# A change to a kernel

A Trainium2 kernel in raw Bass. Each change is traced through the code before it is run; then its result is given, and at the end why.

## The inputs

From the reference program:

~~~python
kernel_name = 'mk_seq_postln_d1_jaxref_r4_b56138'
_drawn_inputs = setup_inputs
def setup_inputs(seed: int=0):
    np.random.seed(seed)
    _w = jnp.asarray
    def _L0_attn_setup():
        import jax, jax.numpy as jnp
        import numpy as np
        import math
        D_MODEL = 512
        NUM_HEADS = 16
        HEAD_DIM = D_MODEL // NUM_HEADS
        key = jax.random.key(seed)
        k_x, k_wqkv, k_bqkv, k_wo, k_bo = jax.random.split(key, 5)
        B, S = (2, 512)
        scale = 1.0 / math.sqrt(D_MODEL)
        return {'x': jax.random.normal(k_x, (B, S, D_MODEL), dtype=jnp.float32), 'w_qkv': jax.random.normal(k_wqkv, (3 * D_MODEL, D_MODEL), dtype=jnp.float32) * scale, 'b_qkv': jax.random.normal(k_bqkv, (3 * D_MODEL,), dtype=jnp.float32) * 0.01, 'w_out': jax.random.normal(k_wo, (D_MODEL, D_MODEL), dtype=jnp.float32) * scale, 'b_out': jax.random.normal(k_bo, (D_MODEL,), dtype=jnp.float32) * 0.01}
    _L0_attn_in = _L0_attn_setup()
    def _L0_ffn_setup():
        import jax, jax.numpy as jnp
        import numpy as np
        ZERO_POINT = 128.0
        def _dequant(wq, scale):
            return (wq.astype(jnp.float32) - ZERO_POINT) * scale[:, None]
        key = jax.random.key(seed)
        ks = jax.random.split(key, 7)
        H, I = (512, 2048)
        B, S = (2, 512)
        hidden_state = jax.random.normal(ks[0], (B, S, H), dtype=jnp.float32)
        gate_w = jax.random.randint(ks[1], (I, H), 0, 64, dtype=jnp.int32)
        up_w = jax.random.randint(ks[2], (I, H), 0, 64, dtype=jnp.int32)
        down_w = jax.random.randint(ks[3], (H, I), 0, 64, dtype=jnp.int32)
        gate_scale = jax.random.uniform(ks[4], (I,), dtype=jnp.float32) * 0.02
        up_scale = jax.random.uniform(ks[5], (I,), dtype=jnp.float32) * 0.02
        down_scale = jax.random.uniform(ks[6], (H,), dtype=jnp.float32) * 0.02
        return {'hidden_state': hidden_state, 'gate_w': gate_w, 'gate_scale': gate_scale, 'up_w': up_w, 'up_scale': up_scale, 'down_w': down_w, 'down_scale': down_scale}
    _L0_ffn_in = _L0_ffn_setup()
    _d = {'L0_attn_x': _L0_attn_in['x'], 'L0_attn_w_qkv': _L0_attn_in['w_qkv'], 'L0_attn_b_qkv': _L0_attn_in['b_qkv'], 'L0_attn_w_out': _L0_attn_in['w_out'], 'L0_attn_b_out': _L0_attn_in['b_out'], 'L0_ffn_gate_w': _L0_ffn_in['gate_w'], 'L0_ffn_gate_scale': _L0_ffn_in['gate_scale'], 'L0_ffn_up_w': _L0_ffn_in['up_w'], 'L0_ffn_up_scale': _L0_ffn_in['up_scale'], 'L0_ffn_down_w': _L0_ffn_in['down_w'], 'L0_ffn_down_scale': _L0_ffn_in['down_scale']}
    _x0 = _d['L0_attn_x']
    _d['L0_attn_x'] = jax.random.normal(jax.random.fold_in(jax.random.key(seed), 1), (4, 512, 512), dtype=_x0.dtype)
    del _x0
    return _d
def setup_inputs(seed=0):
    import zlib
    import numpy as np
    out = dict(_drawn_inputs(seed))
    spreads = {}
    factors = {}
    for name, (base, spread) in spreads.items():
        noise = np.random.default_rng([zlib.crc32(name.encode()), seed]).standard_normal(out[name].shape)
        drawn = base * np.exp(spread * noise) if base else spread * noise
        out[name] = jnp.asarray(drawn.astype(out[name].dtype))
    for name, factor in factors.items():
        out[name] = (out[name] * factor).astype(out[name].dtype)
    return out
~~~

## The kernel

This version passes the check below. Parts that the changes do not touch are left out, as marked.

~~~python
import concourse.bass as bass
from concourse import mybir
from contextlib import ExitStack
from itertools import chain
def postln_block_kernel(nc: bass.Bass, x, w_qkv, b_qkv, w_out, b_out, gate_w, gate_scale, up_w, up_scale,
                        down_w, down_scale, out):
    F32, F32R, I32, U32 = mybir.dt.float32, mybir.dt.float32r, mybir.dt.int32, mybir.dt.uint32
    ALU, ACT = mybir.AluOpType, mybir.ActivationFunctionType
    P = 128
    B, S, D = x.shape
    HD = 32
    H = D // HD
    I = gate_w.shape[0]
    ND = D // P
    NT = S // P
    NI = I // P
    HG = P // HD
    NG = H // HG
    NE = 3 * D
    QH = NT // 2
# ... lines 21 to 28 stand in the diff
    EXACT = 4096
    FLOOR = -3.0e38
    TPR = 4
    NROUND = (NE + D) // (P * TPR)
    STACK = 3 * HD
    STACK_DMAS = 6 * 16
    def tasks_of(hf):
        pairs = [(hf, kb, heads, (QH * hf, QH * hf + 1)) for kb in range(QH * hf + 1) for heads in ((0, 1), (2, 3))]
        return pairs + [(hf, QH * hf + 1, tuple(range(HG)), (QH * hf + 1,))]
    TASKS = tasks_of(0) + tasks_of(1)
# ... lines 39 to 75 stand in the diff
            self.place = {job: before + n for n, job in enumerate(jobs)}
        def bank(self, *job):
            return self.place[job] % 2
        def done(self, *job):
            return self.batches * (PER_BATCH // 2) + self.place[job] // 2 + 1
        def before_it(self, *job):
            return None if self.place[job] < 2 else self.done(*job) - 1
    front_jobs = Jobs(0, FRONT, 0)
    def jobs_of(b, first, ahead):
        if first:
            return Jobs(0, batch_jobs(True, ahead), len(FRONT))
        return Jobs(b - 1, batch_jobs(False, ahead), len(FRONT) + IN_FIRST)
    def jobs_before(b):
        return Jobs(b - 1, batch_jobs(False, True), len(FRONT) + IN_FIRST - PER_BATCH)
    y1_dram = nc.dram_tensor("y1_scratch", (B * S, D), F32, kind="Internal").ap()
# ... lines 91 to 93 left out
    assert NI // TPR == B
# ... lines 95 to 106 left out
    HIDS = NT
    SHIFTS = 4
    TURNS = list(range(9)) + [("y", 0)] + list(range(9, 12)) + [("y", 2)] + list(range(12, NI))
# ... lines 110 to 117 stand in the diff
    with ctx:
        def sb(name, shape, dt=F32, where=ctx):
            return where.enter_context(nc.sbuf_tensor(name, shape, dt))
# ... lines 121 to 125 left out
        x_tok = sb("x_tok", [P, NT, D])
        xT_hi = sb("xT_hi", [P, ND, S], F32R)
        xT_lo = sb("xT_lo", [P, ND, S], F32R)
        z_tok = sb("z_tok", [P, NT, D])
# ... lines 130 to 140 left out
        wT_hi = sb("wT_hi", [P, ND, NE + D], F32R, att)
        wT_lo = sb("wT_lo", [P, ND, NE + D], F32R, att)
# ... lines 143 to 146 left out
        v_tok = sb("v_tok", [P, NT, D], F32, att)
        v_next = sb("v_next", [P, NT, D], F32, att)
        attT_hi = sb("attT_hi", [P, NG, S], F32R, att)
        attT_lo = sb("attT_lo", [P, NG, S], F32R, att)
# ... lines 151 to 193 left out
        bank = [ctx.enter_context(nc.psum_tensor(f"bank{i}", [P, 512], F32)) for i in range(8)]
# ... lines 195 to 209 left out
        pj_full = sem_pair("pj_full")
        pj_drained = sem_pair("pj_drained")
# ... lines 212 to 220 left out
        pv_full = sem("pv_full")
        v_placed = sem("v_placed")
        inv_kept = sem("inv_kept")
        att_hi_done = sem("att_hi_done")
        att_ready = sem("att_ready")
        z_done = sem("z_done")
        stat_done = sem("stat_done")
        mv_done = sem("mv_done")
        var_done = sem("var_done")
        rstd_done = sem("rstd_done")
        y1_done = sem("y1_done")
# ... lines 232 to 263 left out
        def wait_alone(eng, sem, value):
            value = eng.to_reg(value) if not isinstance(value, int) else value
            eng.wait_ge(consts_ready, 1)
            eng.wait_ge(sem, value)
# ... lines 268 to 294 left out
        def _(sp):
# ... lines 296 to 302 left out
            with nc.allow_non_contiguous_dma(reason="a bias per partition"):
                for j in range(HG):
                    sp.dma_start(bias_qk[j:P:HG, :],
                                 b_qkv[0:2 * D].rearrange("(c j d) -> j d c", j=HG, d=HD)[j]).then_inc(bias_loaded, 16)
            sp.dma_start(bias_v[:, :], b_qkv[2 * D:3 * D].partition_broadcast(P)).then_inc(bias_loaded, 16)
# ... lines 308 to 312 left out
            def stack(jobs, b, r):
                wait_alone(sp, pj_drained[jobs.bank("k", r)], jobs.done("k", r))
                if r >= 2:
                    wait_alone(sp, score_full, (b * NG + r - 1) * STEPS)
# ... lines 317 to 320 left out
            stack(front_jobs, 0, 0)
            stack(front_jobs, 0, 1)
            def store_y1(b):
                for t in range(NT):
                    wait_alone(sp, y1_done, b * NT + t + 1)
# ... lines 326 to 330 left out
            def batch(b, first, ahead):
                jobs = jobs_of(b, first, ahead)
                if not first:
                    wait_alone(sp, scanned, b * SCANS)
                if ahead:
                    sp.dma_start(x_tok[:, :, :], of_batch(x_v, b + 1)).then_inc(x_loaded, 16)
                else:
                    sp.wait_ge(y1_stored, 16 * NT)
                    sp.dma_start(x_tok[:, :, :], y1_v[0]).then_inc(x_loaded, 16)
                for g in range(NG):
                    if ("k", g + 2) in jobs.place:
                        stack(jobs, b, g + 2)
                    if g == 1:
# ... lines 344 to 356 stand in the diff
                batch(b, False, True)
            batch(B - 1, False, False)
            def load_piece(m):
# ... lines 360 to 364 left out
            sp.wait_ge(score_full, B * NG * STEPS)
# ... lines 366 to 371 left out
            sp.wait_ge(scanned, B * SCANS)
# ... lines 373 to 375 left out
            store_y1(B - 1)
            sp.wait_ge(y1_stored, 16 * B * NT)
# ... lines 378 to 389 left out
            with sp.Fori(1, B - 1) as b:
                ffn_batch(b, True)
            ffn_batch(B - 1, False)
            store_out(B - 1)
            sp.wait_ge(out_stored, 16 * B * NT)
        @block.gpsimd
        def _(pool):
# ... lines 397 to 403 left out
            nc.gpsimd.affine_select(out=causal[:, S - P:S], in_=causal[:, S - P:S], compare_op=ALU.is_ge, fill=FLOOR,
                                    base=0, pattern=[[-1, P]], channel_multiplier=1).then_inc(consts_ready, 1)
            pool.wait_ge(bias_loaded, 16 * (HG + 2))
# ... lines 407 to 446 stand in the diff
                pool.wait_ge(var2_done, B + t)
                nc.gpsimd.tensor_tensor(ln_rstd[:, t:t + 1], ln_var[:, t:t + 1], half_power[:, t:t + 1],
                                        ALU.pow).then_inc(rstd2_done, 1)
        @block.scalar
        def _(act):
            act.wait_ge(consts_ready, 1)
            nc.scalar.activation(ln_rstd[:, :], half_power[:, :], ACT.Exp).then_inc(pT_evicted[0], 1)
            with act.Fori(0, NROUND // 2) as r:
                for s in range(TPR):
                    act.wait_ge(w_full, r * TPR + s + 1)
                    nc.scalar.activation(by_row(wT_hi, r * (TPR * P) + s * P),
                                         w_bank[s][:, :].rearrange("p (c j d) -> p c j d", c=ND, j=HG),
                                         ACT.Copy).then_inc(w_hi_done, 1)
            act.wait_ge(bias_loaded, 16 * (HG + 2))
            def x_hi(jobs, c):
                act.wait_ge(pj_full[jobs.bank("x", c)], jobs.done("x", c))
                nc.scalar.activation(xT_hi[:, c, :], pj[jobs.bank("x", c)][:, :], ACT.Copy).then_inc(x_hi_done, 1)
            def qk_hi(jobs, b, kind, r):
                n = "qk".index(kind)
                act.wait_ge(pj_full[jobs.bank(kind, r)], jobs.done(kind, r))
# ... lines 467 to 470 left out
                                     bias=bias_qk[:, chunk:chunk + 1]).then_inc(qk_hi_done, 1)
            def exponential(b, v, r):
                g, qb, j = score_at(v, r)
# ... lines 474 to 485 stand in the diff
                    act.wait_ge(att_ready, b * NG + g)
                nc.scalar.activation(attT[:, :], pj[jobs.bank("r", g)][:, :], ACT.Copy).then_inc(inv_kept, 1)
            def att_hi(jobs, b, g):
                act.wait_ge(pj_drained[jobs.bank("r", g)], jobs.done("r", g))
                nc.scalar.activation(attT_hi[:, g, :], attT[:, :], ACT.Copy).then_inc(att_hi_done, 1)
            for c in range(ND):
                x_hi(front_jobs, c)
            for r in range(2):
                if r == 1:
                    with act.Fori(NROUND // 2, NROUND) as r2:
                        for s in range(TPR):
                            act.wait_ge(w_full, r2 * TPR + s + 1)
                            nc.scalar.activation(wT_hi[:, :, bass.ds(r2 * (TPR * P) + s * P, P)],
                                                 w_bank[s][:, :].rearrange("p (c e) -> p c e", c=ND),
                                                 ACT.Copy).then_inc(w_hi_done, 1)
                for n, kind in enumerate("qk"):
# ... lines 502 to 504 left out
                    qk_hi(front_jobs, 0, kind, r)
# ... lines 506 to 515 left out
            def batch(b, first, ahead):
                jobs, over = jobs_of(b, first, ahead), filled(first, ahead)
                for g in range(NG):
                    for s in range(STEPS):
                        v, r = 2 * g + s // PER_HALF, s % PER_HALF
                        at = g * STEPS + s
# ... lines 522 to 527 stand in the diff
                            exponential(b, v + 1, r - 1)
# ... lines 529 to 546 stand in the diff
                            scan(b, SCAN_STEPS.index(at))
                if not ahead:
                    keep_inverse(jobs, b, NG - 1)
                    att_hi(jobs, b, NG - 1)
                    for n in range(len(SCAN_STEPS), SCANS):
                        scan(b, n)
            batch(0, True, True)
            with act.Fori(1, B - 1) as b:
                batch(b, False, True)
            batch(B - 1, False, False)
            def evict_piece(n, weights):
                act.wait_ge(piece_full, n + 1)
                nc.scalar.activation(piece_place(PIECES[n], weights),
                                     piece_bank[n % 2][:, :].rearrange("p (c e) -> p c e", c=TPR),
                                     ACT.Copy).then_inc(piece_evicted(PIECES[n])[0], 1)
# ... lines 562 to 565 left out
            def hidden_hi(b, i):
                act.wait_ge(hid_done, b * NI + i + 1)
                nc.scalar.activation(hid_hi[:, i % HIDS, :], hid[:, i % 2, :], ACT.Copy).then_inc(hid_hi_done, 1)
            def y_hi(b):
                act.wait_ge(up_full, (b + 1) * NI)
                for c in range(ND):
                    act.wait_ge(yT_kept, b * ND + c + 1)
                    nc.scalar.activation(xT_hi[:, c, :], yT_next[:, c, :], ACT.Copy).then_inc(yT_hi_done, 1)
# ... lines 574 to 592 left out
            def ffn_batch(b, ahead):
                turns = turns_of(ahead)
                for n, i in enumerate(turns):
                    if isinstance(i, tuple):
                        for c in (i[1], i[1] + 1):
                            act.wait_ge(yT_full, (b - 1) * ND + c + 1)
                            nc.scalar.activation(yT_next[:, c, :], (gate_acc, up_acc)[c % 2][n % 2][:, :],
                                                 ACT.Copy).then_inc(yT_kept, 1)
# ... lines 601 to 609 left out
        def _(dve):
            nc.vector.memset(ln_stat[:, :, :], 0.0).then_inc(pT_evicted[1], 1)
            nc.vector.memset(ln_mv[:, :, :], 0.0).then_inc(d_done, 1)
            with dve.Fori(0, NROUND // 2) as r:
                for s in range(TPR):
                    first = r * (TPR * P) + s * P
                    dve.wait_ge(w_hi_done, r * TPR + s + 1)
                    nc.vector.tensor_tensor(by_row(wT_lo, first),
                                            w_bank[s][:, :].rearrange("p (c j d) -> p c j d", c=ND, j=HG),
                                            by_row(wT_hi, first).bitcast(F32), ALU.subtract).then_inc(w_free, 1)
            dve.wait_ge(bias_loaded, 16 * (HG + 2))
            dve.wait_ge(consts_ready, 1)
            def x_lo(jobs, count, c):
                dve.wait_ge(x_hi_done, count + c + 1)
                nc.vector.tensor_tensor(xT_lo[:, c, :], pj[jobs.bank("x", c)][:, :], xT_hi[:, c, :].bitcast(F32),
                                        ALU.subtract).then_inc(pj_drained[jobs.bank("x", c)], 1)
            def qk_lo(jobs, b, kind, r):
# ... lines 627 to 629 left out
                nc.vector.scalar_tensor_tensor(
                    out=(q_lo, k_lo)[n][:, :], in0=pj[jobs.bank(kind, r)][:, :], scalar=bias_qk[:, chunk:chunk + 1],
                    in1=(q_hi, k_hi)[n][:, :].bitcast(F32), op0=ALU.add,
                    op1=ALU.subtract).then_inc(pj_drained[jobs.bank(kind, r)], 1)
            def values(jobs, t):
                dve.wait_ge(pj_full[jobs.bank("v", t)], jobs.done("v", t))
                nc.vector.tensor_tensor(v_next[:, t, :], pj[jobs.bank("v", t)][:, :], bias_v[:, :],
                                        ALU.add).then_inc(pj_drained[jobs.bank("v", t)], 1)
# ... lines 638 to 649 left out
            def normalise(jobs, b, g):
                dve.wait_ge(inv_kept, b * NG + g + 1)
                dve.wait_ge(pv_full, b * NG + g + 1)
                nc.vector.tensor_tensor(attT[:, :], pv_acc[g % 2][:, :], attT[:, :], ALU.mult).then_inc(pj_drained[jobs.bank("r", g)], 1)
# ... lines 654 to 657 left out
            def variance(b, mv, var):
                dve.wait_ge(mv, (b + 1) * NT)
                nc.vector.tensor_scalar(ln_var[:, :], ln_mv[:, :, 1], EPS, None, ALU.add).then_inc(var, 1)
            def apply_norm(b, t, rstd, done):
                dve.wait_ge(rstd, b + 1)
                nc.vector.tensor_scalar(z_tok[:, t, :], z_tok[:, t, :], ln_mv[:, t, 0:1], ln_rstd[:, t:t + 1],
                                        ALU.subtract, ALU.mult).then_inc(done, 1)
# ... lines 665 to 668 left out
            with dve.Fori(NROUND // 2, NROUND) as r:
                for s in range(TPR):
                    col = bass.ds(r * (TPR * P) + s * P, P)
                    dve.wait_ge(w_hi_done, r * TPR + s + 1)
                    nc.vector.tensor_tensor(wT_lo[:, :, col], w_bank[s][:, :].rearrange("p (c e) -> p c e", c=ND),
                                            wT_hi[:, :, col].bitcast(F32), ALU.subtract).then_inc(w_free, 1)
# ... lines 675 to 680 left out
            def outputs(jobs, kind, b, t):
                dve.wait_ge(pj_full[jobs.bank(kind, t)], jobs.done(kind, t))
                if t == 0:
                    dve.wait_ge(res_ready, b + 1)
                nc.vector.tensor_tensor(z_tok[:, t, :], pj[jobs.bank(kind, t)][:, :], z_tok[:, t, :],
                                        ALU.add).then_inc(pj_drained[jobs.bank(kind, t)], 1)
            def output_statistics(jobs, kind, b, t):
                dve.wait_ge(pj_drained[jobs.bank(kind, t)], jobs.done(kind, t))
                statistics(b, t, stat_done, mv_done)
            def shift_piece(m):
                dve.wait_ge(fw_loaded[m % INTS], 16 * (m // INTS + 1))
                if m >= SHIFTS:
                    dve.wait_ge(piece_full, PIECES.index(WEIGHTS[m - SHIFTS]) + 1)
# ... lines 694 to 701 left out
            def batch(b, first, ahead):
                jobs, over = jobs_of(b, first, ahead), filled(first, ahead)
                for g in range(NG):
                    for s in range(STEPS):
                        v, r = 2 * g + s // PER_HALF, s % PER_HALF
                        at = g * STEPS + s
                        take(jobs, b, over.get(at, []))
                        if ahead or v + 1 < HALVES:
                            tile_max(b, v + 1, r)
                        if s in TASK_STEPS and TASK_STEPS.index(s) % 2 == 1:
# ... lines 712 to 730 stand in the diff
                    for m in range(SHIFTS):
                        shift_piece(m)
                    dve.wait_ge(scanned, B * SCANS)
                    nc.vector.tensor_reduce(scan_rows[:, :], scan_sums[:, :], mybir.AxisListType.X, ALU.max).then_inc(scan_rows_done, 1)
                    for t in range(NT):
                        outputs(jobs, "f", b, t)
                        output_statistics(jobs, "f", b, t)
            batch(0, True, True)
            with dve.Fori(1, B - 1) as b:
                batch(b, False, True)
            batch(B - 1, False, False)
# ... lines 742 to 749 left out
            def y_lo(b):
                for c in range(ND):
                    dve.wait_ge(yT_hi_done, b * ND + c + 1)
                    nc.vector.tensor_tensor(xT_lo[:, c, :], yT_next[:, c, :], xT_hi[:, c, :].bitcast(F32),
# ... lines 754 to 800 left out
            for t in range(NT):
# ... lines 802 to 805 left out
                if t > 0:
                    apply_norm(LAST + t - 1, t - 1, rstd2_done, out_done)
            apply_norm(LAST + NT - 1, NT - 1, rstd2_done, out_done)
        @block.tensor
        def _(pe):
            pe.wait_ge(consts_ready, 1)
            def transpose_weights(r):
                for s in range(TPR):
# ... lines 814 to 816 left out
                    for c in range(ND):
                        last = nc.tensor.transpose(w_bank[s][:, c * P:(c + 1) * P], w_stage[r][:, s, c * P:(c + 1) * P],
                                                   ident[:, :])
                    last.then_inc(w_full, 1)
            def bank_for(jobs, *job):
                if jobs.before_it(*job) is not None:
                    pe.wait_ge(pj_drained[jobs.bank(*job)], jobs.before_it(*job))
                return pj[jobs.bank(*job)]
            def transpose_x(jobs, b, c):
                if c == 0:
                    pe.wait_ge(x_loaded, b * 16 + 16)
# ... lines 828 to 850 stand in the diff
                for c in range(ND):
                    for n, (a, w) in enumerate(((xT_hi, wT_hi), (xT_hi, wT_lo), (xT_lo, wT_hi))):
                        last = nc.tensor.matmul(acc[:, :], a[:, c, tok], w[:, c, 2 * D:3 * D], start=c == 0 and n == 0,
                                                stop=c == ND - 1 and n == 2)
                        if c == ND - 1 and n == 2:
                            last.then_inc(pj_full[jobs.bank("v", t)], 1)
                        yield
# ... lines 858 to 867 left out
            def transpose_task(b, g, i):
# ... lines 869 to 876 left out
                for m, (j, qb) in enumerate(blocks):
                    last = nc.tensor.transpose(pT[n % 2][:, m * P:(m + 1) * P], probs[qb][:, j, kb * P:(kb + 1) * P],
                                               ident[:, :])
                last.then_inc(pT_full, 1)
            def weighted_values(jobs, first, b, g, m):
                if m == 0 and not (first and g < 2):
                    old, r = (jobs, g - 2) if g >= 2 else (jobs_before(b), g - 2 + NG)
                    pe.wait_ge(pj_drained[old.bank("r", r)], old.done("r", r))
                hf, kb, _, qbs = TASKS[PRODUCTS[m][0]]
                if g == 0 and kb == qbs[-1] or g == 0 and kb == QH * hf and m != 1:
                    pe.wait_ge(v_placed, b * NT + kb + 1)
                for i in PRODUCTS[m]:
                    n = g * BLOCKS + i
                    pe.wait_ge(pT_evicted[n % 2], b * (NG * BLOCKS // 2) + n // 2 + 2)
                q = slice(qbs[0] * P, (qbs[-1] + 1) * P)
                w = len(qbs) * P
                for j in range(HG):
                    i = next(i for i in PRODUCTS[m] if j in TASKS[i][2])
                    first_col = TASKS[i][2].index(j) * w
                    h = g * HG + j
                    last = nc.tensor.matmul(pv_acc[g % 2][j * HD:(j + 1) * HD, q], v_tok[:, kb, h * HD:(h + 1) * HD],
                                            probsT[:, (g * BLOCKS + i) % SLOTS, first_col:first_col + w],
                                            start=kb == 0, stop=kb == qbs[-1])
                if m == len(PRODUCTS) - 1:
                    last.then_inc(pv_full, 1)
            def transpose_inverse(jobs, b, g):
                acc = bank_for(jobs, "r", g)
                pe.wait_ge(inv_done, b * HALVES + 2 * g + 2)
                for qb in range(NT):
                    last = nc.tensor.transpose(acc[:, qb * P:(qb + 1) * P],
                                               inv_wide[:, qb, :, :].rearrange("p j d -> p (j d)"), ident[:, :])
                last.then_inc(pj_full[jobs.bank("r", g)], 1)
# ... lines 909 to 917 stand in the diff
            pe.wait_ge(w_free, NROUND * TPR)
# ... lines 919 to 925 stand in the diff
                    next(work)
            next(work, None)
            def project_out(jobs, kind, b, t):
                acc = bank_for(jobs, kind, t)
                tok = slice(t * P, (t + 1) * P)
                for c in range(NG):
                    if t == 0:
                        pe.wait_ge(att_ready, b * NG + c + 1)
                    for n, (a, w) in enumerate(((attT_hi, wT_hi), (attT_hi, wT_lo), (attT_lo, wT_hi))):
                        last = nc.tensor.matmul(acc[:, :], a[:, c, tok], w[:, c, NE:NE + D], start=c == 0 and n == 0,
                                                stop=c == NG - 1 and n == 2)
                        if c == NG - 1 and n == 2:
                            last.then_inc(pj_full[jobs.bank(kind, t)], 1)
                        yield
            def batch(b, first, ahead):
# ... lines 941 to 949 stand in the diff
                            scores(b, v + 1, r)
                        if s in TASK_STEPS:
# ... lines 952 to 968 stand in the diff
            batch(0, True, True)
            with pe.Fori(1, B - 1) as b:
                batch(b, False, True)
            batch(B - 1, False, False)
            def ffn(w_gate, w_up, w_down, form):
                last_jobs = jobs_of(B - 1, False, False)
                def transpose_y(b, c, acc):
                    if c == 0:
                        pe.wait_ge(y_loaded, b * 16)
                    for t in range(NT):
                        last = nc.tensor.transpose(acc[:, t * P:(t + 1) * P], x_tok[:, t, c * P:(c + 1) * P], ident[:, :])
                    return last
                def transpose_piece(n):
# ... lines 982 to 984 left out
                    acc = piece_bank[n % 2]
                    if piece[0] == "y":
                        transpose_y(1, piece[1], acc).then_inc(piece_full, 1)
                        return
                    m = WEIGHTS.index(piece)
                    pe.wait_ge(fw_shifted, m + 1)
                    for c in range(TPR):
                        last = nc.tensor.transpose(acc[:, c * P:(c + 1) * P], w_shift[:, m % SHIFTS, c * P:(c + 1) * P],
                                                   ident[:, :])
                    last.then_inc(piece_full, 1)
                def gate_up(b, i, n, arrived):
                    cols = slice(i * P, (i + 1) * P)
                    for kind, w, acc, full in (("g", w_gate, gate_acc, gate_full), ("u", w_up, up_acc, up_full)):
                        if isinstance(b, int) and b == 0:
                            pe.wait_ge(*piece_evicted((kind, i)))
                        for c in range(ND):
# ... lines 1001 to 1003 left out
                            last = nc.tensor.matmul(acc[n][:, :], w[:, c, cols], form(xT_lo[:, c, :]), start=False, stop=c == ND - 1)
                        last.then_inc(full, 1)
# ... lines 1006 to 1010 left out
                def down(b, i):
# ... lines 1012 to 1014 left out
                    for t in range(NT):
                        last = down_block(b, i, t)
                    last.then_inc(down_full, 1)
                for t in range(NT - 2, NT):
                    pe.wait_ge(pj_drained[last_jobs.bank("f", t)], last_jobs.done("f", t))
# ... lines 1020 to 1023 left out
                for i in range(NI):
                    if i >= 1:
                        pe.wait_ge(hid_done, i)
                    gate_up(0, i, 0, lambda c: pe.wait_ge(pj_drained[last_jobs.bank("x", c)], last_jobs.done("x", c)))
# ... lines 1028 to 1038 left out
                def ffn_batch(b, ahead):
                    turns = turns_of(ahead)
                    for n, i in enumerate(turns):
                        if n >= 2:
                            before = turns[n - 2]
                            if isinstance(before, tuple):
                                pe.wait_ge(yT_kept, b * ND + before[1] + 2)
                            else:
                                pe.wait_ge(hid_done, b * NI + before + 1)
# ... lines 1048 to 1064 left out
                for t in range(NT):
                    for i in range(NI - 1 if t < 2 else NI - NT, NI):
                        last = down_block(LAST, i, t)
                    last.then_inc(down_full, 1)
# ... lines 1069 to 1092 left out
~~~

## The check

Each version is built for the chip and then run in the instruction-level simulator with its race detector on. The run must end, and the outputs must be finite and agree with the reference within bounds. A version can fail by a data race, a semaphore race, a deadlock, NaN or inf, wrong values, a read of memory that it has not written, or a refusal by the build. The simulator fills memory that was never written with NaN and refuses most reads of bytes that still belong to an earlier tile.

## Change 1, to the kernel above

~~~diff
--- before.py
+++ after.py
@@ -21,8 +21,6 @@
     HALVES = NG * 2
     PER_HALF = QH * HG
     STEPS = 2 * PER_HALF
-    PLACE_STEPS = [1, 3, 6, 9]
-    X_STEPS = [8, 10, 12, 14]
     SCALE = float(HD) ** -0.5
     EPS = 1e-5
     ZERO_POINT = 128.0
@@ -39,37 +37,47 @@
     BLOCKS = len(TASKS)
     TASK_STEPS = [1, 3, 5, 8, 10, 11, 12, 13, 14, 15]
     PRODUCTS = [(0, 1), (2,), (3, 4), (5, 6), (7, 8), (9,)]
-    PRODUCT_STEPS = [4, 6, 11, 13, 15, STEPS]
+    PRODUCT_STEPS = [5, 7, 12, 14, STEPS, STEPS + 1]
     SLOTS = 4
     FRONT = ([("x", c) for c in range(ND)] + [("q", 0), ("k", 0)] + [("v", t) for t in range(NT)] +
              [("q", 1), ("k", 1)])
+    def yields(job):
+        return NT if job[0] == "x" else 3 * ND
     def filling(first, ahead, g):
-        jobs = [("q", g + 2), ("k", g + 2)] if ahead or g + 2 < NG else []
-        if g == 0 and not first:
-            return jobs + [("o", t) for t in range(NT)], [6] * 8 + [3] * 8
-        if g == NG - 2 and ahead:
-            return jobs + [("v", 0), ("v", 1)], [0, 0] + [4] * 6 + [3] * 8
-        if g == NG - 1 and ahead:
-            return jobs + [("v", 2), ("v", 3)], [4] * 8 + [2] * 8
-        return jobs, [3] * 8 + [0] * 8 if jobs else [0] * STEPS
+        qk = [("q", g + 2), ("k", g + 2)] if ahead or g + 2 < NG else []
+        xs = [("x", c) for c in range(ND)]
+        o = [("o", t) for t in range(NT)]
+        if g == 0:
+            if first:
+                return qk, [0] * 10 + [4] * 6
+            return [("v", NT - 1)] + qk + o[:2], [3] * 4 + [4] * 12
+        if g == 1:
+            if first:
+                return qk + xs, [0] * 4 + [4] * 6 + [0] * 2 + [4] * 4
+            return o[2:3] + qk + xs[:2] + o[3:] + xs[2:], [3] * 4 + [4] * 6 + [8] + [4] * 5
+        if not ahead:
+            return [], [0] * STEPS
+        if g == 2:
+            return qk + [("v", 0), ("v", 1)], [0] * 2 + [4] * 6 + [3] * 8
+        return qk + [("v", 2)], [0] * 4 + [3] * 12
     def filled(first, ahead):
         over = {}
         for g in range(NG):
             jobs, counts = filling(first, ahead, g)
-            for n, job in enumerate(jobs):
-                step = next(s for s in range(STEPS) if sum(counts[:s + 1]) >= 3 * ND * (n + 1))
+            need = 0
+            for job in jobs:
+                need += yields(job)
+                step = next(s for s in range(STEPS) if sum(counts[:s + 1]) >= need)
                 over.setdefault(g * STEPS + step + 1, []).append(job)
+            assert need == sum(counts)
         return over
     def batch_jobs(first, ahead):
         jobs = []
         for g in range(NG):
-            jobs += filling(first, ahead, g)[0]
-            if g == NG - 3:
-                jobs += [("x", c) for c in range(ND)]
-            jobs += [("r", g)]
+            jobs += filling(first, ahead, g)[0] + [("r", g)]
         return jobs if ahead else jobs + [("f", t) for t in range(NT)]
     IN_FIRST, PER_BATCH = len(batch_jobs(True, True)), len(batch_jobs(False, True))
-    assert IN_FIRST % 2 == 0 and PER_BATCH % 2 == 0
+    assert PER_BATCH % 2 == 0
     class Jobs:
         def __init__(self, batches, jobs, before):
             self.batches = batches
@@ -110,8 +118,8 @@
     LAST = B - 1
     PER_SCAN = 2
     SCANS = len(scan_v) * PER_SCAN
-    SCAN_STEPS = [2 * STEPS + 9, 2 * STEPS + 11, 3 * STEPS + 5, 3 * STEPS + 7]
-    LATE_SCAN_STEPS = [2, 4]
+    SCAN_STEPS = [2 * STEPS + 12, 2 * STEPS + 14, 3 * STEPS + 10, 3 * STEPS + 12]
+    LATE_SCAN_STEPS = [8, 10]
     def of_batch(view, b):
         return view[bass.ds(b, 1)].rearrange("o p t d -> (o p) t d")
     ctx = ExitStack()
@@ -344,13 +352,14 @@
                         for c in range(ND - 2, ND):
                             wait_alone(sp, pj_full[jobs.bank("x", c)], jobs.done("x", c))
                         load_scan(b, 0)
+                    if g == 2:
                         if not first:
                             store_y1(b - 1)
-                    if g == 2:
                         load_scan(b, 1)
                         if not first:
                             wait_alone(sp, y1_stored, b * (16 * NT))
                             sp.dma_start(z_tok[:, :, :], of_batch(x_v, b)).then_inc(z_loaded, 16)
+                    if g == NG - 1:
                         load_scan(b, 2)
             batch(0, True, True)
             with sp.Fori(1, B - 1) as b:
@@ -407,40 +416,54 @@
             def root(b, var, rstd):
                 pool.wait_ge(var, b + 1)
                 nc.gpsimd.tensor_tensor(ln_rstd[:, :], ln_var[:, :], half_power[:, :], ALU.pow).then_inc(rstd, 1)
-            def apply_norm(b, t):
-                if t == 0:
-                    root(b, var_done, rstd_done)
-                    wait_alone(pool, rstd_done, b + 1)
+            def apply_norm(t):
                 nc.gpsimd.tensor_scalar(z_tok[:, t, :], z_tok[:, t, :], ln_mv[:, t, 0:1], ln_rstd[:, t:t + 1],
                                         ALU.subtract, ALU.mult).then_inc(y1_done, 1)
             def att_lo(b, g):
                 pool.wait_ge(att_hi_done, b * NG + g + 1)
                 nc.gpsimd.tensor_tensor(attT_lo[:, g, :], attT[:, :], attT_hi[:, g, :].bitcast(F32),
                                         ALU.subtract).then_inc(att_ready, 1)
-            def batch(b, first):
+            def place_values(b, first, t):
+                if not first:
+                    wait_alone(pool, pv_full, b * NG)
+                jobs = front_jobs if first else jobs_of(b, False, True) if t == NT - 1 else jobs_before(b)
+                wait_alone(pool, pj_drained[jobs.bank("v", t)], jobs.done("v", t))
+                nc.gpsimd.tensor_copy(v_tok[:, t, :], v_next[:, t, :]).then_inc(v_placed, 1)
+            def batch(b, first, ahead):
                 for g in range(NG):
+                    if g == 0:
+                        for t in range(NT - 1):
+                            place_values(b, first, t)
                     if g > 0:
                         att_lo(b, g - 1)
                     elif not first:
                         att_lo(b - 1, NG - 1)
-                    if g == 1 and not first:
-                        for t in range(NT):
-                            apply_norm(b - 1, t)
+                    if g == 0:
+                        place_values(b, first, NT - 1)
+                    if g == 2 and not first:
+                        root(b - 1, var_done, rstd_done)
+                        if ahead:
+                            wait_alone(pool, rstd_done, b)
+                            for t in range(NT):
+                                apply_norm(t)
                     if g == NG - 1:
                         pool.wait_ge(z_loaded, b * 16 + 16)
                         for t in range(NT):
                             last = nc.gpsimd.tensor_tensor(z_tok[:, t, :], z_tok[:, t, :], bias_o[:, :], ALU.add)
                         last.then_inc(res_ready, 1)
-            batch(0, True)
-            with pool.Fori(1, B) as b:
-                batch(b, False)
+            batch(0, True, True)
+            with pool.Fori(1, B - 1) as b:
+                batch(b, False, True)
+            batch(B - 1, False, False)
             att_lo(B - 1, NG - 1)
             pool.wait_ge(scan_rows_done, 1)
             nc.gpsimd.tensor_reduce(scan_top[:, :], scan_rows[:, :], mybir.AxisListType.XYZWC, ALU.max).then_inc(scan_top_done, 1)
             pool.wait_ge(scan_top_done, 1)
             nc.gpsimd.tensor_scalar(wide_flag[:, :], scan_top[:, :], 0.0, None, ALU.is_gt).then_inc(scan_done, 1)
+            root(B - 1, var_done, rstd_done)
+            wait_alone(pool, rstd_done, B)
             for t in range(NT):
-                apply_norm(B - 1, t)
+                apply_norm(t)
             with pool.Fori(0, B - 1) as b:
                 root(b, var2_done, rstd2_done)
             for t in range(NT):
@@ -474,12 +497,6 @@
                 act.wait_ge(max_done, (b * HALVES + v) * PER_HALF + r + 1)
                 nc.scalar.activation(probs[qb][:, j, :], probs[qb][:, j, :], ACT.Exp, bias=neg_max[:, qb, j:j + 1],
                                      scale=-1.0, accum_out=row_sum[:, qb, j:j + 1]).then_inc(exp_done, 1)
-            def place_values(b, first, t):
-                if not first:
-                    act.wait_ge(pv_full, b * NG)
-                jobs = front_jobs if first else jobs_before(b)
-                act.wait_ge(pj_drained[jobs.bank("v", t)], jobs.done("v", t))
-                nc.scalar.activation(v_tok[:, t, :], v_next[:, t, :], ACT.Copy).then_inc(v_placed, 1)
             def keep_inverse(jobs, b, g):
                 act.wait_ge(pj_full[jobs.bank("r", g)], jobs.done("r", g))
                 if g > 0 or not isinstance(b, int) or b > 0:
@@ -522,6 +539,8 @@
                         for kind, n in over.get(at, []):
                             if kind in "qk":
                                 qk_hi(jobs, b, kind, n)
+                            if kind == "x":
+                                x_hi(jobs, n)
                         if r == 0:
                             exponential(b, v, PER_HALF - 1)
                         elif ahead or v + 1 < HALVES:
@@ -529,18 +548,16 @@
                         if s in TASK_STEPS and TASK_STEPS.index(s) % 2 == 0:
                             evict_task(act, b, g * BLOCKS + TASK_STEPS.index(s),
                                        lambda o, i: nc.scalar.activation(o, i, ACT.Copy))
-                        if s == 0 and g > 0:
+                        if s == 1 and g > 0:
                             keep_inverse(jobs, b, g - 1)
-                        if s == 0 and g == 0 and not first:
+                        if s == 1 and g == 0 and not first:
                             keep_inverse(jobs_before(b), b - 1, NG - 1)
-                        if s == 2 and g > 0:
+                        if s == (STEPS - 1 if g == 1 and not first else 4) and g > 0:
+                            if g == 1 and not first:
+                                act.wait_ge(pj_full[jobs.bank("o", NT - 1)], jobs.done("o", NT - 1))
                             att_hi(jobs, b, g - 1)
-                        if s == 2 and g == 0 and not first:
+                        if s == 4 and g == 0 and not first:
                             att_hi(jobs_before(b), b - 1, NG - 1)
-                        if at in PLACE_STEPS:
-                            place_values(b, first, PLACE_STEPS.index(at))
-                        if g == NG - 3 and s in X_STEPS:
-                            x_hi(jobs, X_STEPS.index(s))
                         if at in LATE_SCAN_STEPS and not first:
                             scan(b - 1, len(SCAN_STEPS) + LATE_SCAN_STEPS.index(at))
                         if at in SCAN_STEPS:
@@ -712,19 +729,21 @@
                             evict_task(dve, b, g * BLOCKS + TASK_STEPS.index(s), nc.vector.tensor_copy)
                         if r == 2:
                             inverse_sum(b, v)
-                        if s == 1 and g > 0:
+                        if s == 3 and g > 0:
                             normalise(jobs, b, g - 1)
-                        if s == 1 and g == 0 and not first:
+                        if s == 3 and g == 0 and not first:
                             normalise(jobs_before(b), b - 1, NG - 1)
                         for kind, n in over.get(at, []):
                             if kind in "qk":
                                 qk_lo(jobs, b, kind, n)
+                            if kind == "x":
+                                x_lo(jobs, (b + 1) * ND, n)
                             if kind == "o":
                                 output_statistics(jobs, kind, b - 1, n)
-                        if g == NG - 3 and s - 1 in X_STEPS:
-                            x_lo(jobs, (b + 1) * ND, X_STEPS.index(s - 1))
-                        if g == 1 and s == 1 and not first:
-                            variance(b - 1, mv_done, var_done)
+                            if kind == "o" and n == NT - 1:
+                                variance(b - 1, mv_done, var_done)
+                        if not first and not ahead and g == 2 and 4 <= s < 4 + NT:
+                            apply_norm(b - 1, s - 4, rstd_done, y1_done)
                 take(jobs, b, over.get(NG * STEPS, []))
                 if not ahead:
                     normalise(jobs, b, NG - 1)
@@ -828,23 +847,25 @@
                 acc = bank_for(jobs, "x", c)
                 for t in range(NT):
                     last = nc.tensor.transpose(acc[:, t * P:(t + 1) * P], x_tok[:, t, c * P:(c + 1) * P], ident[:, :])
-                last.then_inc(pj_full[jobs.bank("x", c)], 1)
-            def project(jobs, x_jobs, r):
-                for n, kind in enumerate("qk"):
-                    acc = bank_for(jobs, kind, r)
-                    e = slice(n * D + r % NG * P, n * D + (r % NG + 1) * P)
-                    for c in range(ND):
-                        if x_jobs is not None and n == 0:
-                            pe.wait_ge(pj_drained[x_jobs.bank("x", c)], x_jobs.done("x", c))
-                        first, final = c == 0, c == ND - 1
-                        nc.tensor.matmul(acc[:, :], wT_hi[:, c, e], xT_hi[:, c, :], start=first, stop=False)
-                        yield
-                        nc.tensor.matmul(acc[:, :], wT_hi[:, c, e], xT_lo[:, c, :], start=False, stop=False)
-                        yield
-                        last = nc.tensor.matmul(acc[:, :], wT_lo[:, c, e], xT_hi[:, c, :], start=False, stop=final)
-                        if final:
-                            last.then_inc(pj_full[jobs.bank(kind, r)], 1)
-                        yield
+                    if t == NT - 1:
+                        last.then_inc(pj_full[jobs.bank("x", c)], 1)
+                    yield
+            def project(jobs, x_jobs, kind, r):
+                n = "qk".index(kind)
+                acc = bank_for(jobs, kind, r)
+                e = slice(n * D + r % NG * P, n * D + (r % NG + 1) * P)
+                for c in range(ND):
+                    if x_jobs is not None:
+                        pe.wait_ge(pj_drained[x_jobs.bank("x", c)], x_jobs.done("x", c))
+                    first, final = c == 0, c == ND - 1
+                    nc.tensor.matmul(acc[:, :], wT_hi[:, c, e], xT_hi[:, c, :], start=first, stop=False)
+                    yield
+                    nc.tensor.matmul(acc[:, :], wT_hi[:, c, e], xT_lo[:, c, :], start=False, stop=False)
+                    yield
+                    last = nc.tensor.matmul(acc[:, :], wT_lo[:, c, e], xT_hi[:, c, :], start=False, stop=final)
+                    if final:
+                        last.then_inc(pj_full[jobs.bank(kind, r)], 1)
+                    yield
             def project_values(jobs, t):
                 acc = bank_for(jobs, "v", t)
                 tok = slice(t * P, (t + 1) * P)
@@ -909,9 +930,10 @@
             for r in range(NROUND // 2):
                 transpose_weights(r)
             for c in range(ND):
-                transpose_x(front_jobs, 0, c)
+                for _ in transpose_x(front_jobs, 0, c):
+                    pass
             pe.wait_ge(w_free, NROUND // 2 * TPR)
-            for _ in project(front_jobs, front_jobs, 0):
+            for _ in chain(project(front_jobs, front_jobs, "q", 0), project(front_jobs, None, "k", 0)):
                 pass
             for r in range(NROUND // 2, NROUND):
                 transpose_weights(r)
@@ -919,7 +941,7 @@
             for t in range(NT):
                 for _ in project_values(front_jobs, t):
                     pass
-            work = project(front_jobs, None, 1)
+            work = chain(project(front_jobs, None, "q", 1), project(front_jobs, None, "k", 1))
             for r in range(PER_HALF):
                 scores(0, 0, r)
                 for _ in range(3):
@@ -941,9 +963,10 @@
                 jobs = jobs_of(b, first, ahead)
                 for g in range(NG):
                     spread, counts = filling(first, ahead, g)
-                    work = chain(project(jobs, jobs if g + 2 == NG else None, g + 2) if spread else [],
-                                 *(project_out(jobs, "o", b - 1, t) for kind, t in spread if kind == "o"),
-                                 *(project_values(jobs, t) for kind, t in spread if kind == "v"))
+                    work = chain(*(project(jobs, jobs if (kind, n) == ("q", NG) else None, kind, n) if kind in "qk" else
+                                   transpose_x(jobs, b + 1, n) if kind == "x" else
+                                   project_out(jobs, "o", b - 1, n) if kind == "o" else
+                                   project_values(jobs, n) for kind, n in spread))
                     for s in range(STEPS):
                         v, r = 2 * g + s // PER_HALF, s % PER_HALF
                         if ahead or v + 1 < HALVES:
@@ -952,17 +975,17 @@
                             transpose_task(b, g, TASK_STEPS.index(s))
                         for _ in range(counts[s]):
                             next(work)
-                        if s == 0 and g > 0:
-                            weighted_values(jobs, first, b, g - 1, len(PRODUCTS) - 1)
-                        if s == 0 and g == 0 and not first:
-                            weighted_values(jobs_before(b), False, b - 1, NG - 1, len(PRODUCTS) - 1)
+                        if STEPS + s in PRODUCT_STEPS and g > 0:
+                            weighted_values(jobs, first, b, g - 1, PRODUCT_STEPS.index(STEPS + s))
+                        if STEPS + s in PRODUCT_STEPS and g == 0 and not first:
+                            weighted_values(jobs_before(b), False, b - 1, NG - 1, PRODUCT_STEPS.index(STEPS + s))
                         if s in PRODUCT_STEPS:
                             weighted_values(jobs, first, b, g, PRODUCT_STEPS.index(s))
-                        if g == NG - 3 and s in X_STEPS:
-                            transpose_x(jobs, b + 1, X_STEPS.index(s))
                     transpose_inverse(jobs, b, g)
                 if not ahead:
-                    weighted_values(jobs, first, b, NG - 1, len(PRODUCTS) - 1)
+                    for m in range(len(PRODUCTS)):
+                        if PRODUCT_STEPS[m] >= STEPS:
+                            weighted_values(jobs, first, b, NG - 1, m)
                     for t in range(NT):
                         for _ in project_out(jobs, "f", b, t):
                             pass
~~~

### Trace

1. The hunks in order.
 - Constants: PLACE_STEPS and X_STEPS go; PRODUCT_STEPS becomes [5,7,12,14,16,17].
 - `filling`, `filled` and `batch_jobs` are rebuilt: x becomes ordinary filling, v3 moves into g0 of its own batch, o2 and o3 into g1. The assert on IN_FIRST goes.
 - Scan steps become 44, 46, 58, 60, and the late ones 8, 10.
 - SP: `store_y1` moves to g2, `load_scan(b, 2)` to g3.
 - Pool: gains `place_values` (v_next to v_tok, v_placed); the norm moves to g2; the last batch is split off.
 - ACT: `place_values` goes; x_hi is driven by `over`; keep_inverse at s1, att_hi at s4, or s15 in g1 of later batches.
 - DVE: normalise at s3, x_lo by `over`, variance after o3, and apply_norm in the last batch.
 - PE: `transpose_x` and `project` become per-job generators; two products cross into the next g.

2. Do the counts fit? B=4, NG=ND=NT=4, STEPS=16; x takes 4 yields, the others 12.
 - g0 later: 12+24+24=60, counts 12+48.
 - g1 later: 12+24+8+12+8=64, counts 12+24+8+20, 16 entries.
 - g1 first: 24+16=40, counts 24+16.
 - g2: 48, counts 24+24. g3: 36, counts 36. g0 first: 24.
 - The last batch has zeros in g2 and g3. Every `next(work)` has a yield, and the assert holds.

3. Does an odd IN_FIRST break bank parity? The first batch has 3+7+5+4=19 jobs, a later one 6+9+5+4=24, FRONT 12. Batch 1 starts at place 31, and `jobs_before` at 31-24=7. Its r3 is 7+23=30, and the first batch has 12+18=30. v0 is 7+17=24 against 12+12=24; r2 is 26 against 26. Only PER_BATCH must be even for `self.batches * (PER_BATCH // 2)`, and 24 is. Parity closes.

4. Does the PJ ring deadlock? In g1 later the order is o2 (s0-3), q (4-6), k (7-9), x0 and x1 (s10), o3 (11-13), x2 (14), x3 (15), r.
 - x1 waits for k, drained by DVE at s10 after tile_max of s10, whose scores PE issued before the work.
 - o3 waits for x0, drained at s11; DVE's task eviction there has its transpose ahead of o3 on PE.
 - x3 waits for o3, drained at s14. r waits for x2, drained at s15. x3 is drained at g2 s0.
 - q in g0 (s4) and in g1 (s4) waits for r of the previous g, drained by normalise at s3; k of g2 starts at s5.
 - v3 of g0 waits for v2, drained by `take(... NG * STEPS ...)`. No cycle.

5. Can x_hi overwrite xT while q3, k3 or v3 still need batch b? v3 runs in g0; q3 and k3 precede x0 on PE. The Trainium skill's tensor page says matmuls start and complete in program order, so `pj_full` of x0 means they have finished. The new batch's reader q4 waits on all four x drains, and k4 follows it. Ordered.

6. Probability slots: transpose n must follow the product that reads n-4. Tasks at [1,3,5,8,10,...,15]: task 7 (s13) needs task 3, product m2 at s12. Task 9 (s15) needs task 5, m3 at s14. Next g: task 0 (17) needs 6 at 14; task 1 (19) needs 7 at 16; task 3 (24) needs 9 at 17. All hold. Each product also waits `pT_evicted` for its own tasks, all transposed at earlier steps.

7. `place_values` on Pool.
 - v_tok overwrite: `pv_full` at b*NG comes from the last product of (b-1, 3), now PE g0 s1; the first reader is m0 at s5 with v_placed ≥ b*4+1. m4 wants 3 and m5 wants 4, in the next g's s0 and s1.
 - v3 is copied after att_lo(b-1, 3), which needs ACT g0 s4; DVE drains v3 at s4. No cycle.
 - v_next reuse: v0 of b+1 is written after its pj_full, and PE waited v_placed before that. v3 of b+1 likewise comes after m5 in g1.
 - Operands are fp32 SBUF copies, legal on GpSimd.

8. attT: project_out of batch b-1 now reads attT_hi until g1 s13. Does att_hi(b, 0) overwrite it? At s15 it first waits `pj_full[jobs.bank("o", NT - 1)]`. att_lo follows att_hi_done. keep_inverse(b, 1) at g2 s1 waits att_ready b*4+1, which Pool gives in g1. The first batch uses s4 with no o readers. Closed.

9. normalise moved behind `inverse_sum` of s2, so its wait on inv_kept no longer precedes the rewrite of inv_wide. Is that rewrite racing PE's transpose_inverse? tile_max at s0 to s2 waits on scores that PE issues after transpose_inverse of the previous g, and PE completes in order. In the last batch at g3, v+1=7 still runs tile_max. Ordered by another route.

10. y1 path. Variance runs at g1 s14 after o3's statistics. Pool's root in g2 follows att_lo(b, 1), which needs ACT s4. In the last batch DVE s4 waits rstd_done ≥ 3, and ACT s4 needs only tile_max of s3 and normalise of s3. y1_done gets 8 from Pool, 4 from DVE, 4 from Pool. DVE's four come after rstd_done, Pool's last four after var_done=4, which DVE gives later. So two writers never compete. ln_rstd is rewritten only after that same var_done. In the attention batches ln_mv is rewritten after res_ready, which follows Pool's norm or, for the last batch's own statistics, DVE's norm through y1_done, y1_stored and z_loaded.

11. SP: the scanned wait at batch start now clears at ACT g0 s10. ACT's qk_hi of r2 at s7 and s10 does not wait on stack 2, as far as printed; lines 467 to 470 are left out. PE needs stack 2 at g1 s8. load_scan(b, 1) follows store_y1, needed at step 58 (g3 s10), after y1 of g2. z_loaded then feeds Pool in g3. load_scan and scan bodies are left out. x_tok is overwritten by load_scan(b, 0) only after pj_full of x2 and x3.

12. `take` is left out; it now meets kind "x", and already had to skip "q" and "k". Front calls to project and transpose_x are rewritten with matching signatures, and 8 times 3 yields cover q1 and k1.

13. Forecast: nothing printed breaks. The riskiest new access is att_hi(b, 0) into attT_hi while o3 of the previous batch still reads it; the wait on o3's pj_full closes it. Residual doubt lies in the unseen bodies of `take`, `load_scan` and `scan`.

Verdict before the run: it passes the check (chance of passing: 83 in 100).

### Result

The version passed the check. It also gave the right result on a Trainium2 chip.

## Why change 1 passed

A near version failed with a data race:

~~~text
RaceCondition: Single-core race (core 0)
READ(attT_lo) without proper synchronization with prior op WRITE(attT_lo) which is Pool instruction #28, but this READ is only synchronized with Pool instructions through #27.
Prior Instruction I-624 :  PL TensorTensor wait:S[att_hi_done]>=R[Pool_tmp_621] out=[dt.float32r@attT_lo_set:[[2048, 128], [1, 512]]] in=[dt.float32@attT_set:[[512, 128], [1, 512]], dt.float32@attT_hi_set:[[2048, 128], [1, 512]]] op=AluOpType.subtract  update:S[att_ready]++1
[cut]
~~~

From that version to this one (the hunks that bear on the fault; 2 others are left out):

~~~diff
--- before.py
+++ after.py
@@ -51,18 +51,14 @@
             if first:
                 return qk, [0] * 10 + [4] * 6
-            if ahead:
-                return [("v", NT - 1)] + qk + o[:1], [3] * STEPS
-            return [("v", NT - 1)] + qk + o[:2], [3] * 8 + [4, 5] * 4
+            return [("v", NT - 1)] + qk + o[:2], [3] * 4 + [4] * 12
         if g == 1:
             if first:
-                return qk + xs, [0] * 4 + [3] * 8 + [4] * 4
-            early, late = (o[1], o[2]) if ahead else (o[2], o[3])
-            return [early] + qk + xs[:2] + [late] + xs[2:], [3] * 12 + [8, 5, 7, 8]
+                return qk + xs, [0] * 4 + [4] * 6 + [0] * 2 + [4] * 4
+            return o[2:3] + qk + xs[:2] + o[3:] + xs[2:], [3] * 4 + [4] * 6 + [8] + [4] * 5
         if not ahead:
             return [], [0] * STEPS
         if g == 2:
-            before = [] if first else o[3:]
-            return before + qk + [("v", 0)], [3 if before else 0] * 4 + [3] * 12
-        return [("v", 1)] + qk + [("v", 2)], [3] * STEPS
+            return qk + [("v", 0), ("v", 1)], [0] * 2 + [4] * 6 + [3] * 8
+        return qk + [("v", 2)], [0] * 4 + [3] * 12
     def filled(first, ahead):
         over = {}
@@ -553,9 +549,11 @@
                             evict_task(act, b, g * BLOCKS + TASK_STEPS.index(s),
                                        lambda o, i: nc.scalar.activation(o, i, ACT.Copy))
-                        if s == 0 and g > 0:
+                        if s == 1 and g > 0:
                             keep_inverse(jobs, b, g - 1)
-                        if s == 0 and g == 0 and not first:
+                        if s == 1 and g == 0 and not first:
                             keep_inverse(jobs_before(b), b - 1, NG - 1)
-                        if s == 4 and g > 0:
+                        if s == (STEPS - 1 if g == 1 and not first else 4) and g > 0:
+                            if g == 1 and not first:
+                                act.wait_ge(pj_full[jobs.bank("o", NT - 1)], jobs.done("o", NT - 1))
                             att_hi(jobs, b, g - 1)
                         if s == 4 and g == 0 and not first:
~~~

The easiest place to break is `attT_hi`/`attT_lo` chunk 0. This change moves `o[2:3]` and `o[3:]` into g1, so `project_out` of batch b-1 reads both buffers until g1 s13, while `att_hi` and then `att_lo` of batch b, group 0 rewrite them in the same g1. Earlier all four o jobs ran in g0, and `keep_inverse`'s wait on `pj_full` of r0 came after them on the in-order PE.

Now `att_hi` runs at s15 and first executes `act.wait_ge(pj_full[jobs.bank("o", NT - 1)], jobs.done("o", NT - 1))`. o3's last matmul, the `attT_lo` one, gives that increment. Matmuls complete in program order (Trainium skill, tensor engine page), so o0 to o2 are finished too. `att_lo` follows through `att_hi_done`.

The near version had `if s == 4 and g > 0` with no such wait. With `ahead`, its o2 ran at g1 s13 and s14, and its o3 in g2. Its message names a Pool write of `attT_lo`, gated only by `att_hi_done`, and a read synchronized only through Pool #27, not #28. The reader is cut: likely a `project_out` matmul of o2 or o3, after `att_lo(b, 0)`. The rule, that a compute engine's rewrite must be ordered after another engine's last read of the old value, is inferred from the message and the code.

The trace in hindsight. The forecast was right, and step 8 decided it: it found o3 reading until g1 s13, quoted the o3 `pj_full` wait, and carried it to `att_lo` by `att_hi_done`. The recount gives the same figures: job totals 19 and 24, places 31 and 7, yields 60, 64, 40, 48 and 36, y1_done 8+4+4. 

Steps 9, 11 and 12 rested partly on left-out lines, among them lines 467 to 470 and the bodies of `tile_max` and `inverse_sum`, `load_scan` and `scan`, and on a guess that `take` skips "x". The pass settles those doubts for the simulator; the chip result was also right, though it does not show the absence of a race there.

To carry over. When readers of a buffer are moved later, into a stretch where the next batch rewrites it, look for a wait, before the first engine of the rewriting chain, on the last moved reader's completion.
